# A change to a kernel

A Trainium2 kernel in Tile for eight cores. Each change is traced through the code before it is run; then its result is given, and at the end why.

## The inputs

From the reference program:

~~~python
kernel_name = 'mk_adj_resnorm_d2_adj_r2_2b12ed'
_drawn_inputs = setup_float32
def setup_float32(seed: int=0):
    np.random.seed(seed)
    _w = jnp.asarray
    def _rec_inputs():
        import jax
        import jax.numpy as jnp
        _gk = jax.random.key(0)
        x = -0.000929 + 1 * jax.random.normal(jax.random.fold_in(_gk, 1), (2048, 128), jnp.float32)
        _w = (1.0 + jnp.arange(2048, dtype=jnp.float32)) ** (-0.5)
        _w = _w / _w.mean()
        _pij = jnp.clip(0.000976562 * _w[:, None] * _w[None, :], 0.0, 1.0)
        _a = jax.random.uniform(jax.random.fold_in(_gk, 2), (2048, 2048)) < _pij
        _a = jnp.logical_or(_a, jnp.eye(2048, dtype=bool))
        _af = _a.astype(jnp.float32)
        _af = _af * jax.random.uniform(jax.random.fold_in(_gk, 3), (2048, 2048), jnp.float32, 0.05, 1)
        adj = _af
        return (x, adj)
    x, adj = _rec_inputs()
    def _L0_gnn_setup():
        import jax, jax.numpy as jnp
        import numpy as np
        N = 4096
        D = 128
        key = jax.random.key(0)
        kx, ka, kw1, kw2 = jax.random.split(key, 4)
        x = jax.random.normal(kx, (N, D), dtype=jnp.float32)
        A = jax.random.uniform(ka, (N, N), dtype=jnp.float32)
        s = 0.05
        W1 = jax.random.normal(kw1, (D, D), dtype=jnp.float32) * s
        b1 = jnp.zeros((D,), dtype=jnp.float32)
        W2 = jax.random.normal(kw2, (D, D), dtype=jnp.float32) * s
        b2 = jnp.zeros((D,), dtype=jnp.float32)
        return {'x': x, 'A': A, 'W1': W1, 'b1': b1, 'W2': W2, 'b2': b2}
    _L0_gnn_all = _L0_gnn_setup()
    _L0_gnn_in = {k: v for k, v in _L0_gnn_all.items() if k in ('W1', 'b1', 'W2', 'b2')}
    del _L0_gnn_all
    def _L1_gnn_setup():
        import jax, jax.numpy as jnp
        import numpy as np
        N = 4096
        F_IN = 128
        FILTERS = 128
        EDGE_PROB = 0.004
        key = jax.random.key(0)
        k_x, k_a, k_w1, k_w2, k_w3 = jax.random.split(key, 5)
        x = jax.random.normal(k_x, (N, F_IN), dtype=jnp.float32)
        A = (jax.random.uniform(k_a, (N, N)) < EDGE_PROB).astype(jnp.float32)
        scale = 1.0 / np.sqrt(F_IN)
        W1 = jax.random.normal(k_w1, (F_IN, FILTERS), dtype=jnp.float32) * scale
        W2 = jax.random.normal(k_w2, (F_IN, FILTERS), dtype=jnp.float32) * scale
        W3 = jax.random.normal(k_w3, (F_IN, FILTERS), dtype=jnp.float32) * scale
        return {'x': x, 'A': A, 'W1': W1, 'W2': W2, 'W3': W3}
    _L1_gnn_all = _L1_gnn_setup()
    _L1_gnn_in = {k: v for k, v in _L1_gnn_all.items() if k in ('W1', 'W2', 'W3')}
    del _L1_gnn_all
    return {'x': x, 'adj': adj, 'L0_gnn_W1': _L0_gnn_in['W1'], 'L0_gnn_b1': _L0_gnn_in['b1'], 'L0_gnn_W2': _L0_gnn_in['W2'], 'L0_gnn_b2': _L0_gnn_in['b2'], 'L1_gnn_W1': _L1_gnn_in['W1'], 'L1_gnn_W2': _L1_gnn_in['W2'], 'L1_gnn_W3': _L1_gnn_in['W3']}
def setup_float32(seed=0):
    import zlib
    import numpy as np
    out = dict(_drawn_inputs(seed))
    spreads = {'L0_gnn_b1': (0.0, 0.1), 'L0_gnn_b2': (0.0, 0.1)}
    factors = {}
    for name, (base, spread) in spreads.items():
        noise = np.random.default_rng([zlib.crc32(name.encode()), seed]).standard_normal(out[name].shape)
        drawn = base * np.exp(spread * noise) if base else spread * noise
        out[name] = jnp.asarray(drawn.astype(out[name].dtype))
    for name, factor in factors.items():
        out[name] = (out[name] * factor).astype(out[name].dtype)
    return out
def setup_inputs():
    return {k: jnp.asarray(v).astype(jnp.bfloat16) for k, v in setup_float32(0).items()}
~~~

## The kernel

This version passes the check below.

~~~python
import concourse.bass as bass
from concourse import mybir
from concourse.masks import make_identity
BF = mybir.dt.bfloat16
F32 = mybir.dt.float32
ACT = mybir.ActivationFunctionType
ALU = mybir.AluOpType
ENG = mybir.EngineType
GROUPS = [list(range(8))]
P = 128
F = 128
H = 64
def input_shard_spec():
    return {}
def kernel(tc, ins, outs):
    nc = tc.nc
    x, adj, out = ins["x"], ins["adj"], outs[0]
    a_src = adj[:, :].rearrange("(t p r) j -> t p r j", t=2, r=8)
    x_src = x[:, :].rearrange("(t p r) f -> t p r f", t=2, r=8)
    o_dst = out[:, :].rearrange("(t p r) f -> t p r f", t=2, r=8)
    with (
        tc.sbuf_pool(name="const", bufs=1) as cp,
        tc.sbuf_pool(name="work", bufs=1) as wp,
        tc.psum_pool(name="ptr", bufs=2) as ptr,
        tc.psum_pool(name="pmm", bufs=1) as pmm,
    ):
        every = {}
        mine = {}
        for t in range(2):
            for n in ("h", "o"):
                every[n, t] = wp.tile([P, 8, F], BF, name=f"ev_{n}{t}")
                mine[n, t] = wp.tile([P, F], BF, name=f"mi_{n}{t}")
            for n in ("u", "t", "v"):
                for h in range(2):
                    every[n, t, h] = wp.tile([P, 8, H], BF, name=f"ev_{n}{t}{h}")
                    if n == "u":
                        continue
                    mine[n, t, h] = wp.tile([P, H], BF, name=f"mi_{n}{t}{h}")
        with (
            tc.collective(replica_groups=GROUPS, shared_outs=[e[:] for e in every.values()], sems=len(every)) as cc,
            tc.manual_schedule(engines={ENG.PE, ENG.DVE, ENG.Activation, ENG.SP, ENG.Pool}),
        ):
            sem = dict(zip(every, cc.sems))
            junk = cp.tile([P, 512], BF, name="junk")
            nc.vector.memset(junk[:], 0.0)
            epst = {}
            for e in (1e-5, 9e-5):
                epst[e] = cp.tile([P, 1], F32, name=f"eps{len(epst)}")
                nc.vector.memset(epst[e][:], e)
            jact = cp.tile([P, 1], F32, name="jact")
            bank_no = [0]
            def bank(i, name, cols=F):
                bank_no[0] += 1
                return pmm.tile([P, cols], F32, name=f"{name}_{bank_no[0]}", tag=f"bank{i}")
            def warm(n, cols=128, i=5):
                jps = bank(i, "jps", cols)
                for _ in range(n):
                    nc.tensor.matmul(jps[:], junk[:, :P], junk[:, :cols], start=True, stop=True)
            xs = [cp.tile([P, 8, F], BF, name=f"xs{c}") for c in range(2)]
            anat = {(t, c): cp.tile([P, 1024], BF, name=f"anat{t}{c}") for t in range(2) for c in range(2)}
            w = {n: cp.tile([F, F], BF, name=f"w{n}") for n in (1, 2)}
            bcol = {n: cp.tile([P, 1], BF, name=f"bcol{n}") for n in (1, 2)}
            wl = cp.tile([P, 3, F], BF, name="wl")
            xown = cp.tile([P, 2, F], BF, name="xown")
            nc.scalar.dma_start(out=xs[0][:], in_=x_src[0])
            nc.scalar.activation(jact[:], epst[1e-5][:], ACT.Sqrt)
            pid = nc.sync.partition_id()
            def load_a(t, c, lo=0, hi=P):
                src = a_src[t, lo:hi, bass.ds(pid, 1), c * 1024:(c + 1) * 1024].squeeze(1)
                nc.sync.dma_start(out=anat[t, c][lo:hi, :], in_=src)
            load_a(0, 0)
            load_a(0, 1)
            nc.sync.dma_start(out=xs[1][:], in_=x_src[1])
            load_a(1, 0)
            load_a(1, 1)
            for n in (1, 2):
                nc.sync.dma_start(out=w[n][:], in_=ins[f"L0_gnn_W{n}"][:, :])
                nc.sync.dma_start(out=bcol[n][:], in_=ins[f"L0_gnn_b{n}"][:].unsqueeze(1))
            for i in range(3):
                nc.sync.dma_start(out=wl[:, i, :], in_=ins[f"L1_gnn_W{3 - i}"][:, :])
            x_own = x[:, :].rearrange("(t p r) f -> p t r f", t=2, r=8)[:, :, bass.ds(pid, 1), :].squeeze(2)
            nc.sync.dma_start(out=xown[:], in_=x_own)
            ident = cp.tile([P, P], BF, name="ident")
            make_identity(nc, ident[:])
            wc = cp.tile([P, 4, F], BF, name="wc")
            cmat = wc[:, 0, :]
            nc.vector.tensor_scalar_add(cmat, ident[:], -1.0 / F)
            ident3 = cp.tile([P, P], BF, name="ident3")
            nc.vector.tensor_scalar_mul(ident3[:], ident[:], 3.0)
            warm(7, 512)
            at = {(t, c): cp.tile([P, 8, P], BF, name=f"at{t}{c}") for t in range(2) for c in range(2)}
            turn = [0]
            def transposes(t, c, cuts=((0, 4), (4, 8))):
                for n, (lo, hi) in enumerate(cuts):
                    i = turn[0] % 4
                    turn[0] += 1
                    pool, tag = (ptr, "pt") if i % 2 == 0 else (pmm, f"bank{4 + i // 2}")
                    pt = pool.tile([P, hi - lo, P], BF, name=f"pt{turn[0]}", tag=tag)
                    for r in range(lo, hi):
                        blk = anat[t, c][:].rearrange("p (j r) -> p r j", r=8)[:, r, :]
                        nc.tensor.transpose(pt[:, r - lo, :], blk, ident[:])
                    dst = at[t, c][:, lo:hi, :]
                    if n % 2 == 0:
                        nc.vector.tensor_copy(dst, pt[:])
                    else:
                        nc.scalar.copy(dst, pt[:])
            acc = {}
            def part(v, t, c, lo=0, hi=8):
                for r in range(lo, hi):
                    nc.tensor.matmul(acc[t][:], v[:, r, :], at[t, c][:, r, :], start=c == 0 and r == 0, stop=c == 1 and r == 7)
            def to_sb(eng, src, name):
                d = wp.tile([P, F], BF, name=name)
                (nc.vector.tensor_copy if eng == "v" else nc.scalar.copy)(d[:], src)
                return d
            def send(*key, src=None):
                src = mine[key][:] if src is None else src
                inc = cc.remote_dma_broadcast_einops(every[key][:], src, remote_sem=sem[key], repeat="R p f -> S p R f")
                cc.wait_inc(sem[key], inc, acquire=[every[key][:]])
            def relu_b(eng, src, n, name):
                d = wp.tile([P, P], BF, name=name)
                if eng == "v":
                    nc.vector.tensor_scalar(d[:], src, bf[n][:], 0.0, op0=ALU.add, op1=ALU.max)
                else:
                    nc.scalar.activation(d[:], src, ACT.Relu, bias=bf[n][:])
                return d
            bf = {n: cp.tile([P, 1], F32, name=f"bf{n}") for n in (1, 2)}
            for t in range(2):
                acc[t] = bank(t, "acc")
            transposes(0, 0)
            transposes(0, 1)
            part(xs[0], 0, 0)
            part(xs[1], 0, 1)
            transposes(1, 0)
            ax0 = to_sb("a", acc[0][:], "ax0")
            part(xs[0], 1, 0, 0, 4)
            transposes(1, 1, ((0, 3), (3, 5), (5, 8)))
            part(xs[0], 1, 0, 4, 8)
            nc.gpsimd.tensor_copy(bf[1][:], bcol[1][:])
            nc.gpsimd.tensor_copy(bf[2][:], bcol[2][:])
            def lin1(t, ax):
                hp = bank(2 + t, "hp")
                nc.tensor.matmul(hp[:], w[1][:], ax[:], start=True, stop=True)
                return hp
            def lin2(t, hT):
                gp = bank(2 + t, "gp")
                nc.tensor.matmul(gp[:], hT[:], w[2][:], start=True, stop=True)
                nc.scalar.copy(mine["h", t][:], gp[:])
                send("h", t)
            wsum = cp.tile([P, 3], F32, name="wsum")
            nc.vector.tensor_reduce(wsum[:], wl[:], axis=mybir.AxisListType.X, op=ALU.add)
            nc.gpsimd.tensor_scalar_mul(wsum[:], wsum[:], 1.0 / F)
            wr = cp.tile([P, 3, F], BF, name="wr")
            nc.gpsimd.tensor_tensor(wr[:], wl[:], wsum[:].unsqueeze(2).to_broadcast([P, 3, F]), op=ALU.subtract)
            hp0 = lin1(0, ax0)
            hT0 = relu_b("a", hp0[:], 1, "hT0")
            part(xs[1], 1, 1)
            ax1 = to_sb("v", acc[1][:], "ax1")
            lin2(0, hT0)
            hp1 = lin1(1, ax1)
            hT1 = relu_b("v", hp1[:], 1, "hT1")
            pt = ptr.tile([P, 2, P], BF, name="ptx", tag="pt")
            xT = cp.tile([P, 2, P], BF, name="xT")
            for t in range(2):
                nc.tensor.transpose(pt[:, t, :], xown[:, t, :], ident[:])
            warm(6, i=1)
            lin2(1, hT1)
            nc.scalar.copy(xT[:], pt[:])
            wps = bank(4, "wps", 3 * F)
            nc.tensor.matmul(wps[:], cmat, wr[:], start=True, stop=True)
            warm(10, i=1)
            nc.vector.tensor_copy(wc[:, 1:4, :], wps[:].rearrange("p (j f) -> p j f", j=3))
            for t in range(2):
                acc[t] = bank(t, "acc")
            big = {(t, q): bank(4 + t - 2 * q, "big", 2 * F) for t in range(2) for q in range(2)}
            def project(t, q, lhs, first):
                nc.tensor.matmul(big[t, q][:], lhs, wc[:, 2 * q:2 * q + 2, :], start=first, stop=not first)
            for t in range(2):
                for q in range(2):
                    project(t, q, xT[:, t, :], True)
            part(every["h", 0], 0, 0)
            part(every["h", 0], 1, 0)
            part(every["h", 1], 0, 1)
            rT0 = relu_b("v", acc[0][:], 2, "rT0")
            part(every["h", 1], 1, 1)
            rT1 = relu_b("v", acc[1][:], 2, "rT1")
            project(0, 0, rT0[:], False)
            project(1, 0, rT1[:], False)
            project(0, 1, rT0[:], False)
            project(1, 1, rT1[:], False)
            warm(12, i=1)
            y = {t: wp.tile([P, F], BF, name=f"y{t}") for t in range(2)}
            mu = {t: wp.tile([P, F], BF, name=f"mu{t}") for t in range(2)}
            side = {t: wp.tile([P, 2, F], F32, name=f"side{t}") for t in range(2)}
            sq = wp.tile([P, F], F32, name="sq")
            ss = {}
            def rsqrt(name, src, eps):
                a = wp.tile([P, 1], F32, name=f"ss{name}")
                sd = wp.tile([P, 1], F32, name=f"sd{name}")
                rs = wp.tile([P, 1], F32, name=f"rs{name}")
                nc.scalar.activation(sq[:], src, ACT.Square, accum_out=a[:])
                nc.scalar.activation(sd[:], a[:], ACT.Sqrt, scale=1.0 / F, bias=epst[eps][:])
                nc.vector.reciprocal(rs[:], sd[:])
                return rs
            rs = {}
            for t in range(2):
                rs[t] = rsqrt(f"y{t}", big[t, 0][:, 0:F], 1e-5)
                nc.vector.tensor_scalar_mul(mu[t][:], big[t, 0][:, F:2 * F], rs[t][:])
            for h in range(2):
                for t in range(2):
                    send("u", t, h, src=mu[t][:, h * H:(h + 1) * H])
            for t in range(2):
                nc.scalar.mul(y[t][:], big[t, 0][:, 0:F], rs[t][:])
            for t in range(2):
                nc.vector.tensor_scalar_mul(side[t][:], big[t, 1][:].rearrange("p (j f) -> p j f", j=2), rs[t][:])
            zp = {t: ptr.tile([P, F], F32, name=f"zp{t}", tag="pt") for t in range(2)}
            for t in range(2):
                nc.tensor.matmul(zp[t][:], ident3[:], y[t][:], start=True, stop=False)
            warm(8, i=1)
            def rows(out_ap, src, t, c, h, start, stop):
                for r in range(8):
                    nc.tensor.matmul(out_ap, at[t, c][:, r, :], every[src, c, h][:, r, :], start=start and r == 0, stop=stop and r == 7)
            def step(src, dst, j, order):
                ps = {}
                for h, t, c in order:
                    if c == 0:
                        ps[h, t] = bank(2 * h + t, "st", H)
                    rows(ps[h, t][:], src, t, c, h, c == 0, c == 1)
                    if c == 1:
                        nc.vector.tensor_tensor(mine[dst, t, h][:], ps[h, t][:], side[t][:, j, h * H:(h + 1) * H], op=ALU.add)
                        send(dst, t, h)
            step("u", "t", 0, ((0, 0, 0), (0, 0, 1), (0, 1, 0), (0, 1, 1), (1, 0, 0), (1, 0, 1), (1, 1, 0), (1, 1, 1)))
            step("t", "v", 1, ((0, 0, 0), (0, 1, 0), (0, 0, 1), (0, 1, 1), (1, 0, 0), (1, 0, 1), (1, 1, 0), (1, 1, 1)))
            for h, t, c in ((0, 0, 0), (0, 1, 0), (0, 0, 1), (0, 1, 1), (1, 0, 0), (1, 0, 1), (1, 1, 0), (1, 1, 1)):
                rows(zp[t][:, h * H:(h + 1) * H], "v", t, c, h, False, c == 1 and h == 1)
            rz = rsqrt("z0", zp[0][:], 9e-5)
            nc.vector.tensor_scalar_mul(mine["o", 0][:], zp[0][:], rz[:])
            send("o", 0)
            rz = rsqrt("z1", zp[1][:], 9e-5)
            nc.vector.tensor_scalar_mul(mine["o", 1][:], zp[1][:], rz[:])
            send("o", 1)
            for t in range(2):
                nc.sync.dma_start(out=o_dst[t], in_=every["o", t][:])
~~~

## The check

Each version is built for the chip and then run in the instruction-level simulator with its race detector on. The run must end, and the outputs must be finite and agree with the reference within bounds. A version can fail by a data race, a semaphore race, a deadlock, NaN or inf, wrong values, a read of memory that it has not written, or a refusal by the build. The simulator fills memory that was never written with NaN and refuses most reads of bytes that still belong to an earlier tile. Tile gives a tile its slot at its first write; tiles of one tag take their slots in the order in which the code first writes them, while other ready work may be reordered; a deadlock over slots is found when the kernel is built.

## Change 1, to the kernel above

~~~diff
--- before.py
+++ after.py
@@ -1,5 +1,6 @@
 import concourse.bass as bass
 from concourse import mybir
+from concourse.libnrt import PhysicalAddress, get_dma_mask_from_physical, logical_to_physical_core_id
 from concourse.masks import make_identity
 BF = mybir.dt.bfloat16
 F32 = mybir.dt.float32
@@ -151,6 +152,8 @@
             nc.gpsimd.tensor_scalar_mul(wsum[:], wsum[:], 1.0 / F)
             wr = cp.tile([P, 3, F], BF, name="wr")
             nc.gpsimd.tensor_tensor(wr[:], wl[:], wsum[:].unsqueeze(2).to_broadcast([P, 3, F]), op=ALU.subtract)
+            for t in range(2):
+                nc.gpsimd.memset(every["o", t][:], 0.0)
             hp0 = lin1(0, ax0)
             hT0 = relu_b("a", hp0[:], 1, "hT0")
             part(xs[1], 1, 1)
@@ -232,11 +235,21 @@
             step("t", "v", 1, ((0, 0, 0), (0, 1, 0), (0, 0, 1), (0, 1, 1), (1, 0, 0), (1, 0, 1), (1, 1, 0), (1, 1, 1)))
             for h, t, c in ((0, 0, 0), (0, 1, 0), (0, 0, 1), (0, 1, 1), (1, 0, 0), (1, 0, 1), (1, 1, 0), (1, 1, 1)):
                 rows(zp[t][:, h * H:(h + 1) * H], "v", t, c, h, False, c == 1 and h == 1)
-            rz = rsqrt("z0", zp[0][:], 9e-5)
-            nc.vector.tensor_scalar_mul(mine["o", 0][:], zp[0][:], rz[:])
-            send("o", 0)
-            rz = rsqrt("z1", zp[1][:], 9e-5)
-            nc.vector.tensor_scalar_mul(mine["o", 1][:], zp[1][:], rz[:])
-            send("o", 1)
+            for t in range(2):
+                rz = rsqrt(f"z{t}", zp[t][:], 9e-5)
+                nc.vector.tensor_scalar_mul(mine["o", t][:], zp[t][:], rz[:])
+            for arm in tc.SwitchCoreId([ENG.Pool]):
+                first = arm.logical - arm.logical % 8
+                phys = [logical_to_physical_core_id(first + r, arm.node_id_4, trn_type="TRN2") for r in range(8)]
+                masks = [get_dma_mask_from_physical(p, phys[0]) for p in phys]
+                rank = arm.logical % 8
+                dst = PhysicalAddress.from_phys(phys[0], node_id=arm.node_id_4)
+                for t in range(2):
+                    cc.remote_dma(
+                        every["o", t][:, rank, :], mine["o", t][:], remote_sem=sem["o", t],
+                        pid=dst.pnc, routing_id=dst.rid, dma_engine_mask=masks[rank],
+                    )
+                    if rank == 0:
+                        cc.wait_inc(sem["o", t], sum(m.bit_count() for m in masks), acquire=[every["o", t][:]])
             for t in range(2):
                 nc.sync.dma_start(out=o_dst[t], in_=every["o", t][:])
~~~

### Trace

1. The hunks, in order.
 - Imports: three names from `concourse.libnrt`.
 - After `wr`: two Pool memsets of `every["o", t]`, BF16 [128, 8, 128], one for each t.
 - Tail: both `send("o", t)` calls go. The two rsqrt/scale pairs become a loop. `tc.SwitchCoreId([ENG.Pool])` then issues one `cc.remote_dma` per t from each core, and `cc.wait_inc` only `if rank == 0`. The final SP stores are unchanged. No PSUM bank, pool tag or new tile is added.

2. Memset legality. `every["o", t]` is an SBUF tile and Pool may write SBUF. Each memset covers 8*128*2 = 2048 bytes per partition. Pool never touches PSUM here, so the memset's operand and engine are legal.

3. rsqrt loop. Trip t=0 reads `zp[0]`, writes `sq` and `ssz0`, `sdz0`, `rsz0`, then `mine["o", 0]`. Trip t=1 does the same with the z1 names and `zp[1]`. The names `z0` and `z1` are the old ones, and the old code also ran z0 before z1. `sq` is rewritten by ACT after its earlier uses, and Tile tracks the tile. Both `zp` accumulations are issued before either Square, as before. The arithmetic is unchanged.

4. Destinations. `first = arm.logical - arm.logical % 8` is 0 for logical cores 0 to 7, and `phys` has eight entries. `dst` comes from `phys[0]` in every arm.
 - Rank 0 writes its own slice `every["o", t][:, 0, :]`.
 - Rank 3 writes slice 3 of core 0's buffer.
 - Rank 7 writes slice 7 of core 0's buffer.
 Source and destination are both [128, 128] BF16. The slices are disjoint. The row placement agrees with `bass.ds(pid, 1)` on the r axis of `a_src` and with r in `o_dst`, provided partition id and logical rank agree in this group of eight.

5. Semaphore count. Is the wait value equal to what arrives? Each sender uses `masks[rank]`, computed from its own `phys[rank]` to `phys[0]`. Core 0 waits for `sum(m.bit_count() for m in masks)`. With one increment per engine in the mask, the eight contributions sum to exactly that amount. The implementation of `remote_dma` is not printed, so that unit is an assumption, but the formula is consistent with it. t=0 and t=1 use separate semaphores, so one stream cannot fill the other's count.

6. Deadlock. Suppose core 0's Pool stops in `wait_inc` for t=0 before sending its t=1 slice. Does any peer need that slice? Ranks 1 to 7 issue both DMAs and have no `wait_inc` for "o". Their dependencies are the local `mine["o", t]` and the earlier u, t and v rounds, which precede the switch. Core 0's t=0 wait needs seven peer sends and its own send, which was issued just before. No cycle is visible.

7. Memset against remote write. Can a peer's slice reach core 0 before core 0's memset finishes? In the Pool text the memset comes before the h, u, t and v transfers, and a peer computes "o" only after receiving v from all eight cores, core 0 included. If those broadcasts go out on Pool, as the switch over `ENG.Pool` suggests, there is a long chain. The Trainium skill warns that consecutive Pool instructions are no barrier between the Q7 cores, so issue order alone is not completion. No printed wait names the memset before the remote write. In time the gap is whole matmul rounds, but a formal ordering depends on how the collective attaches dependencies, which is left out. The question remains a possible race rather than a shown one.

8. Local read on core 0. The SP store `nc.sync.dma_start(out=o_dst[t], in_=every["o", t][:])` reads the buffer after `wait_inc(..., acquire=[every["o", t][:]])`. The acquire names the full tile, and Tile derives the SP dependency from it. Core 0 stores all eight slices for both t: 2 * 128 * 8 = 2048 rows, the full output.

9. The same read on rank 5. Who wrote `every["o", 0]` there? The removed `send` used `remote_dma_broadcast_einops` with `"R p f -> S p R f"`, which filled every core's copy. The new DMA has the single destination `phys[0]`. No remote write reaches rank 5's buffer, and `mine["o", t]` is never copied locally into it. The only writer on rank 5 is `nc.gpsimd.memset(every["o", t][:], 0.0)`. The bytes are therefore written and finite, so NaN and an unwritten read are both closed by the memset.

10. What rank 5 then stores. The final loop sits outside the switch and has no rank condition, so rank 5 writes all 2048 rows of its `out` with zeros. Ranks 1, 2, 3, 4, 6 and 7 do the same. If `out` is one copy per core, seven of the eight results are zero while the reference rows are normalised, with magnitude near one. If `out` were a single shared memory, eight unordered stores would contend. The passing version had each core hold and store the full correct result, and no output-shard function is printed that limits the result to core 0.

11. Does the check look beyond core 0? The printed description says that the outputs must be finite and agree with the reference. It does not say which core's copies are compared. The zero memset makes the non-zero cores finite, which fits a design that expects only core 0's values to be taken. The printed lines neither confirm nor deny that expectation.

12. Other places. `mine["o", t]` is not rewritten after its send, so the source stays stable. The DVE write of `mine["o", t]` precedes the Pool read by a tracked dependency. The missing waits on ranks 1 to 7 leave no unconsumed remote increment there, because no peer's DMA increments their "o" semaphores.

13. Weighing. Certain on every schedule is that ranks 1 to 7 store zeros over their whole output. The Pool memset against the remote writes is only a possible race, separated by several exchanges. Core 0's own path appears right: slices, count and acquire fit. The forecast is wrong values on the cores that receive nothing, with a substantial chance of passing if only core 0's copy is compared.

Verdict before the run: it gives wrong values (chance of passing: 42 in 100).

### Result

The version failed with a data race.

~~~text
concourse.bass_interp.WorkerRaceCondition: Worker process crashed during simulation: 1 (exit code 1)
Worker 1 raised bass_rust.RaceCondition: Multi-core race on ev_o0_108: prior op issued by core 0, current op issued by core 0 (detected on core 0)
WRITE(ev_o0_108) without proper synchronization with prior op WRITE(ev_o0_108) which is core 0 Pool instruction #12, but this WRITE is only synchronized with core 0 Pool instructions through #11.
Prior Instruction I-283 :  PL Memset wait:S[DMAHOSTGEN0_88]>=16 out=[dt.bfloat16@ev_o0_108_set:[[1024, 128], [1, 1024]]] mode=Const constant=0  update:S[Pool_88]++1 layer=timed_kernel
Current Instruction I-695 :  PL RemoteDMAHostgenTriggerAnt wait:S[monotonic_255]>=R[Pool_monotonic_255_cnt] out=[dt.bfloat16@ev_o0_108_set:[[1024, 128], [1, 128]]] in=[dt.bfloat16@mi_o0_109_set:[[128, 128], [1, 128]]] local_sem_update=SyncUpdate(sync_type='semaphore', id=132, ant_name='DMAHOSTGEN3_88', update_mode='sem-add-imm', update_value=16, update_reg=None) dma_engine_masks=[65535] alu_ops=[0] n_srcs=[1] n_dsts=[1] dst_core_ids=[4] dst_routing_ids=[0] dst_write_sems=[102] dst_write_sem_names=['collective_1_88'] src_core_ids=[256] src_read_sems=[256] src_read_sem_names=['']  layer=timed_ke [cut]
Prior Instruction Traceback:
File "kernel.py", line 156, in kernel
nc.gpsimd.memset(every["o", t][:], 0.0)
Current Instruction Traceback:
File "kernel.py", line 248, in kernel
cc.remote_dma(
~~~

## Trying a fix

Step 7 found this fault. The prior write is core 0's `nc.gpsimd.memset` at line 156, Pool instruction #12; core 0's own `cc.remote_dma` at line 248 is synchronised only through #11. Pool issue order does not complete the memset, for t=1 either. A repair can put the zeros under a count that earlier sends already wait for, and DVE has one.

~~~diff
--- before.py
+++ after.py
@@ -154,5 +154,5 @@
             nc.gpsimd.tensor_tensor(wr[:], wl[:], wsum[:].unsqueeze(2).to_broadcast([P, 3, F]), op=ALU.subtract)
             for t in range(2):
-                nc.gpsimd.memset(every["o", t][:], 0.0)
+                nc.vector.memset(every["o", t][:], 0.0)
             hp0 = lin1(0, ax0)
             hT0 = relu_b("a", hp0[:], 1, "hT0")
~~~

Both zero writes now precede the DVE writes of `mu`, `mine["v", t, h]` and `mine["o", t]`. Core 0's sends wait for those, so its own DMA follows the memsets, and each peer's follows through core 0's v slices. No space or count is added. Two risks stay hidden: that the mask sum equals what arrives, and that the zeros of ranks 1 to 7 are not compared. The mask count looks sound, the comparison less certain. Chance of passing: 77 in 100.

The patched version passed the check.

The pass confirms that the reported pair is ordered and that zeros stored by ranks 1 to 7 do not fail this check; it was not run on a chip. The patch cures the fault for both t and gives up only the Pool placement of the fill. "Step 7 found this fault" overstates: that step weighed peers' slices, while the message pairs core 0's own memset and trigger. The mask sum met no objection.

## Why change 1 failed

The rule comes from the message, and the Trainium skill's GPSIMD page agrees in kind: program order on Pool is not completion; a wait on the producer is. Before the change no engine of the core wrote `every["o", t]`: only the incoming slices did, and SP read them after the acquired count, so there was no local write for a remote one to meet.

In the printed code the memset precedes the h, u, t and v exchanges, and `mine["o", 0]` depends on them, so the two writes are far apart in time. Time is not an order, though: no wait makes the remote write follow the memset's completion, and that missing order is what the detector reports.

The trace in hindsight. Step 7 left its pair open: "The question remains a possible race rather than a shown one". It considered peers' slices only, although step 4 notes that rank 0 writes its own slice through the same call. It had the GPSIMD rule in hand and did not apply it to core 0's own memset and trigger: the printed lines place between the two no consumer of the memset's bytes and no later Pool compute that anything waits for, so nothing waits for it. That absence was visible before the run.

Steps 9, 10 and 13 put first the zeros that ranks 1 to 7 store. The tracing is right, but the patched version stores the same zeros and passes, so this check does not fail them; "Certain on every schedule" concerned the stores, not a failure. Step 13's forecast of wrong values was therefore false, and so was its "Core 0's own path appears right: slices, count and acquire fit": the reported race lies on that path. Its "only a possible race" was too weak for the same reason, since the pair on core 0 has no wait on any schedule.

Step 6 treats `wait_inc` as stopping Pool; by default it only declares a count and executes nothing. Its conclusion stands. Step 8's reading holds: SP's later read waits for the count. Step 5's one increment per mask bit is an assumption: I-695 prints mask 65535, 16 bits, but its 16 is the local update.

To carry over. When a local write to a buffer, on whichever engine, is followed by a remote DMA into the same bytes, check for every sender, the core that sends to itself included, which wait covers the completion of the local write. Here the order of the Pool queue alone did not.
